# A change to a kernel

A Trainium2 kernel in raw Bass. Each change is traced through the code before it is run; then its result is given, and at the end why.

## The inputs

The reference program's inputs, by name, type and shape:

~~~text
x: float32 [8, 128, 128]
ctx_768: float32 [8, 128, 96]
L0_attn_W_in: float32 [128, 684]
L0_attn_W_out: float32 [256, 128]
L0_attn_dt_bias: float32 [4]
L0_attn_D_param: float32 [4]
L0_attn_Bn_g: float32 [64]
L0_attn_Bn_b: float32 [64]
L0_attn_Cn_g: float32 [64]
L0_attn_Cn_b: float32 [64]
L0_xattn_w_q: float32 [128, 1024]
L0_xattn_w_kv: float32 [96, 2048]
L0_xattn_w_out: float32 [1024, 128]
L0_xattn_b_out: float32 [128]
L0_ffn_w1: float32 [8, 512, 128]
L0_ffn_w2: float32 [8, 128, 256]
L0_ffn_router_w: float32 [8, 128]
L1_attn_W_qkv: float32 [384, 128]
L1_attn_b_qkv: float32 [384]
L1_attn_W_out: float32 [128, 128]
L1_attn_b_out: float32 [128]
L1_xattn_Wq: float32 [128, 1024]
L1_xattn_Wk: float32 [96, 1024]
L1_xattn_Wv: float32 [96, 1024]
L1_xattn_Wo: float32 [1024, 128]
L1_xattn_bo: float32 [128]
L1_xattn_q_down: float32 [128, 32]
L1_xattn_q_up: float32 [32, 1024]
L1_xattn_q_alpha: float32 [1]
L1_xattn_k_down: float32 [96, 32]
L1_xattn_k_up: float32 [32, 1024]
L1_xattn_k_alpha: float32 [1]
L1_xattn_v_down: float32 [96, 32]
L1_xattn_v_up: float32 [32, 1024]
L1_xattn_v_alpha: float32 [1]
L1_xattn_o_down: float32 [1024, 32]
L1_xattn_o_up: float32 [32, 128]
L1_xattn_o_alpha: float32 [1]
L1_xattn_Wk_ipa: float32 [96, 1024]
L1_xattn_Wv_ipa: float32 [96, 1024]
L1_ffn_w_router: float32 [128, 8]
L1_ffn_w_gating: float32 [128, 8]
L1_ffn_w_gate: float32 [8, 128, 512]
L1_ffn_w_up: float32 [8, 128, 512]
L1_ffn_w_down: float32 [8, 512, 128]
~~~

## The kernel

This version passes the check below. Parts that the changes do not touch are left out, as marked.

~~~python
from contextlib import ExitStack
import numpy as np
import concourse.bass as bass
from concourse import mybir
F32 = mybir.dt.float32
BF16 = mybir.dt.bfloat16
F32R = mybir.dt.float32r
ALU = mybir.AluOpType
ACT = mybir.ActivationFunctionType
AX = mybir.AxisListType.X
P = 128
NB = 8
# ... lines 13 to 22 left out
NE = 8
HALF = NB * P // 2
# ... lines 25 to 37 left out
    def wait(self, n=None):
# ... lines 39 to 197 left out
    upper, strict, after = (sb(n, [P, P]) for n in ("upper", "strict", "after"))
# ... lines 199 to 314 left out
class MixSteps:
    NI = NB * IPA
    def __init__(self, pg, ctx, start, last_banks):
        self.pg, self.w, self.start = pg, pg.cross_w[1], start
        (self.alpha_scaled, self.ready, self.read, self.added, self.zeroed, self.norm_order, self.var_ready, self.rstd_ready,
         self.xn_ready) = pg.sems("fl", "alpha_scaled ready read added zeroed norm_order var_ready rstd_ready xn_ready")
# ... lines 321 to 329 left out
        self.counter = {u: start.s_read if u[0] == "S" else self.added if u[0] in "qkvo" else self.read for u in uses}
        self.nth = {u: sum(self.counter[v] is self.counter[u] for v in uses[:i + 1]) for i, u in enumerate(uses)}
        self.before = {u: uses[i - 2] for i, u in enumerate(uses) if i >= 2 and u not in self.own_bank}
# ... lines 333 to 508 left out
    def vector_product(self, dve, c, h):
# ... lines 510 to 515 left out
        self.pg.nc.vector.scalar_tensor_tensor(self.half(c, h), self.bank(u)[0:rows, :], self.alpha[0:rows, m:m + 1], self.half(c, h),
                                               ALU.mult, ALU.add).then_inc(self.added, 1)
# ... lines 518 to 1047 left out
        before = {u: max([count[v] for v in uses[:i] if bank_of(v) == bank_of(u)], default=0) for i, u in enumerate(uses)}
# ... lines 1049 to 1530 left out
        self.before = {(u, b): ([v for v, c in last[:i] if c == b] or [None])[-1] for i, (u, b) in enumerate(last)}
# ... lines 1532 to 2107 left out
class FeedForward:
# ... lines 2109 to 2267 left out
    def tensor(self, pe, last_sum):
        pg, layer, nc, K, FT, EARLY, BK = self.pg, self.layer, self.pg.nc, self.K, self.FT, self.EARLY, self.BK
        PER, TB, F = 2 * FT, HALF // P, FT * P
# ... lines 2271 to 2298 left out
        def output(e, n):
            p = e % 2
            pe.wait_ge(h_done, PER * e + (n + 1) * FT)
            if e:
                pe.wait_ge(x_done, 2 * e - 1 + n)
            elif n:
                pe.wait_ge(lg_read, K)
            for b in range(TB):
                for t in range(FT):
                    mm = nc.tensor.matmul(y_ps[n][:, b * D:(b + 1) * D], h[n][:, t, b * P:(b + 1) * P],
                                          down[p][:, t, :], start=(t == 0), stop=(t == FT - 1))
            mm.then_inc(y_ready, 1)
# ... lines 2311 to 2336 left out
        for n in range(2):
            output(0, n)
        for e in range(1, NE):
# ... lines 2340 to 2350 left out
            for n in range(2):
                output(e, n)
    def scalar(self, act):
        pg, layer, nc, K, FT, EARLY, BK = self.pg, self.layer, self.pg.nc, self.K, self.FT, self.EARLY, self.BK
        PER, TB, F = 2 * FT, HALF // P, FT * P
# ... lines 2356 to 2403 left out
    def vector(self, dve):
        pg, layer, nc, K, FT, EARLY, BK = self.pg, self.layer, self.pg.nc, self.K, self.FT, self.EARLY, self.BK
        PER, TB, F = 2 * FT, HALF // P, FT * P
# ... lines 2407 to 2476 left out
class TransposedFeedForward(FeedForward):
    LAG = 3
    def __init__(self, pg, ctx, side):
        super().__init__(pg, 1, ctx, side)
        (self.d_high, self.d_low, self.high_done, self.split_done, self.out_done, self.scaled, self.added, self.cw_done,
         self.cwt_ready, self.cwt_copied, self.cw_out, self.cw_in_even, self.cw_in_odd, self.turned, self.out_in) = pg.sems("tf", (
            "down_high down_low h_high h_low out_done scaled added weights_done weights_transposed weights_copied "
            "weights_out even_weights_in odd_weights_in turned_back out_in"))
        self.PER, self.N = 2 * self.FT, NE * 2 * self.FT
    def late_buffers(self, ctx, side, o, qk, vo):
        FT, F = self.FT, self.FT * P
# ... lines 2488 to 2545 left out
    def sync(self, sp, early_ready, early_count):
# ... lines 2547 to 2551 left out
        def broadcast(e):
            if e >= 2:
                sp.wait_ge(self.scaled, 2 * e - 2)
            sp.dma_start(self.cw_all[e % 2], cw_dram[e].partition_broadcast(P)).then_inc((self.cw_in_even, self.cw_in_odd)[e % 2], 16)
# ... lines 2556 to 2571 left out
    def gpsimd(self, pool):
        nc, V = self.pg.nc, self.pg.nc.gpsimd
        def add(e, n):
            pool.wait_ge(self.scaled, 2 * e + n + 1)
            if e >= 2:
                pool.wait_ge(self.added, 2 * e + n - 3)
            acc = self.acc[:, HALF * n:HALF * (n + 1)]
            V.tensor_tensor(acc, acc, self.tmp[n], ALU.add).then_inc(self.added, 1)
        self.gpsimd_rstd(pool, NB - 1)
        for b in range(self.EARLY, NB):
            self.gpsimd_low(pool, b, self.late_copied, b - self.EARLY + 1)
        for e in range(1, NE):
            if e >= 2:
                add(e - 1, 0)
            if e + 1 < NE:
                self.weights_low(pool, e + 1)
                self.down_low(pool, e + 1)
            if e >= 2:
                add(e - 1, 1)
    def tensor(self, pe, last_sum):
        pg, nc, K = self.pg, self.pg.nc, self.K
        FT, PER, N, LAG, TB = self.FT, self.PER, self.N, self.LAG, HALF // P
        xs, (dh, dl) = self.xs, self.down_parts
        def hidden(i):
            e, n, t = self.split(i)
            p, cols = e % 2, slice(n * HALF, (n + 1) * HALF)
            if i % PER == 0:
                pe.wait_ge(self.w_low, e + 1)
            for g, ps in enumerate((self.gate_ps[i % 2], self.up_ps[i % 3])):
                if g == 0 and i >= 2:
                    pe.wait_ge(self.act_done, i - 1)
                if g == 1 and i >= 3:
                    pe.wait_ge(self.h_done, i - 2)
                for q, (wp, xp) in enumerate(((self.low, 0), (self.high, 1), (self.high, 0))):
                    mm = nc.tensor.matmul(ps[:, :], wp[p][:, g, t * P:(t + 1) * P], xs[xp][:, cols], start=(q == 0), stop=(q == 2))
            mm.then_inc(self.gu_ready, 1)
        def output(i):
            e, n, t = self.split(i)
            p = e % 2
            if i % PER == 0:
                pe.wait_ge(self.d_low, e + 1)
            if e and t == 0:
                pe.wait_ge(self.scaled, 2 * e - 1 + n)
            pe.wait_ge(self.split_done, i + 1)
            for q, (wp, hp) in enumerate(((dl, self.h_high), (dh, self.h_low), (dh, self.h_high))):
                mm = nc.tensor.matmul(self.y_ps[n][:, :], wp[p][:, t, :], hp[i % 4], start=(t == 0 and q == 0), stop=(t == FT - 1 and q == 2))
            mm.then_inc(self.out_done, 1)
        def logits():
            pe.wait_ge(self.router_in, 16 * K)
            pe.wait_ge(self.late_copied, 2)
            for b in range(NB):
                mm = nc.tensor.matmul(self.lg_ps[:, b * K * NE:(b + 1) * K * NE], self.xt[:, b, :], self.w_router[:, :], start=True, stop=True)
            mm.then_inc(self.lg_ready, 1)
        def transpose_weights(n):
            if n:
                pe.wait_ge(self.cwt_copied, 1)
            else:
                pe.wait_ge(self.cw_done, 1)
            for b in range(TB):
                mm = nc.tensor.transpose(self.cwt_ps[:, b * P:(b + 1) * P], self.cw[:, n * TB + b, :], pg.ident[:, :])
            mm.then_inc(self.cwt_ready, 1)
        def turn_back(m, part):
            b0, n = self.turns[m]
            for b in range(n):
                cols = slice((b0 + b) % TB * P, ((b0 + b) % TB + 1) * P)
                src = self.tmp[b0 // TB][:, cols] if part else self.acc[:, (b0 + b) * P:(b0 + b + 1) * P]
                mm = nc.tensor.matmul(self.turned_ps[m][:, b * P:(b + 1) * P], src, pg.ident[:, :], start=(part == 0 and b == 0),
                                      stop=(part == 1 and b == n - 1))
            return mm
        pe.wait_ge(self.low_ready, TB)
        hidden(0)
        hidden(1)
        pe.wait_ge(last_sum, 4)
        self.tensor_transpose(pe, NB - 2, self.xt_ps[0], self.xt_ready)
        hidden(2)
        pe.wait_ge(self.late_copied, 1)
        self.tensor_transpose(pe, NB - 1, self.xt_ps[1], self.xt_ready)
        hidden(3)
        logits()
        output(0)
        pe.wait_ge(self.low_ready, NB)
        for i in range(4, N):
            hidden(i)
# ... lines 2655 to 2670 stand in the diff
    def scalar(self, act):
        nc, N, PER = self.pg.nc, self.N, self.PER
        s, lg = self.s, self.lg
        def silu(i):
            act.wait_ge(self.gu_ready, i + 1)
            if i >= 4:
                act.wait_ge(self.split_done, i - 3)
            nc.scalar.activation(s[i % 4], self.gate_ps[i % 2][:, :], ACT.Silu).then_inc(self.act_done, 1)
        def high(i):
            act.wait_ge(self.h_done, i + 1)
            if i >= 4:
                act.wait_ge(self.out_done, i - 3)
            nc.scalar.copy(self.h_high[i % 4], s[i % 4]).then_inc(self.high_done, 1)
        def copy_late(b):
            self.scalar_copy(act, b, self.xt_ps[b - self.EARLY], self.xt_ready, b - self.EARLY + 1, self.late_copied)
        def copy_weights(n):
            act.wait_ge(self.cwt_ready, n + 1)
            nc.scalar.copy(self.cw_t[:, n * HALF:(n + 1) * HALF], self.cwt_ps).then_inc(self.cwt_copied, 1)
        silu(0)
        silu(1)
        copy_late(NB - 2)
        silu(2)
        high(0)
        copy_late(NB - 1)
        high(1)
        silu(3)
        high(2)
        for i in range(4, N):
            e, k = i // PER, i % PER
            silu(i)
            high(i - 1)
            if i == 4:
                act.wait_ge(self.sub_done, 1)
                nc.scalar.activation(lg[:, :, :, :], lg[:, :, :, :], ACT.Exp).then_inc(self.e_done, 1)
            if i in (6, 7):
                copy_weights(i - 6)
            if 0 < e < NE - 1 and k == 2:
                self.weights_high(act, e + 1)
            if 0 < e < NE - 1 and k == 4:
                self.down_high(act, e + 1)
        high(N - 1)
    def vector(self, dve):
        pg, V, K, N, FT, PER = self.pg, self.pg.nc.vector, self.K, self.N, self.FT, self.PER
        s, lg, mx, sm, pr, total = self.s, self.lg, self.mx, self.sm, self.pr, self.total
        o = Order(dve, self.order_sem)
        def product(i):
            dve.wait_ge(self.act_done, i + 1)
            V.tensor_tensor(s[i % 4], s[i % 4], self.up_ps[i % 3][:, :], ALU.mult).then_inc(self.h_done, 1)
        def low(i):
            dve.wait_ge(self.high_done, i + 1)
            V.tensor_tensor(self.h_low[i % 4], s[i % 4], self.h_high[i % 4], ALU.subtract).then_inc(self.split_done, 1)
        def scale(e, n):
            cols = slice(HALF * n, HALF * (n + 1))
            dve.wait_ge(self.out_done, PER * e + FT * (n + 1))
            dve.wait_ge((self.cw_in_even, self.cw_in_odd)[e % 2], 16 * (e // 2 + 1))
            if e >= 2:
                dve.wait_ge(self.added, 2 * (e - 2) + n + 1)
            V.tensor_tensor(self.tmp[n] if e else self.acc[:, cols], self.y_ps[n][:, :], self.cw_all[e % 2][:, cols],
# ... lines 2729 to 2734 stand in the diff
                                ALU.mult).then_inc(self.scaled, 1)
        def router_shift():
            dve.wait_ge(self.lg_ready, 1)
            src = self.lg_ps.rearrange("p (b k e) -> p b k e", b=NB, k=K)
            for k in range(K):
                V.tensor_scalar(lg[:, :, k, :], src[:, :, k, :], 10.0 if k else 1.0, None, ALU.mult).then_inc(self.lg_read, 1)
            dve.wait_ge(self.lg_read, K)
            o.after(V.tensor_reduce(mx[:, :, :], lg[:, :, :, :], AX, ALU.max))
            V.tensor_tensor(lg[:, :, :, :], lg[:, :, :, :], bc(mx[:, :, :].unsqueeze(3), [P, NB, K, NE]),
                            ALU.subtract).then_inc(self.sub_done, 1)
        def router_weights():
            dve.wait_ge(self.e_done, 1)
            both = pr[:, :, 0, :]
            o.after(V.tensor_reduce(sm[:, :, :], lg[:, :, :, :], AX, ALU.add))
            o.after(V.reciprocal(sm[:, :, :], sm[:, :, :]))
            o.after(V.tensor_tensor(pr[:, :, :, :], lg[:, :, :, :], bc(sm[:, :, :].unsqueeze(3), [P, NB, K, NE]), ALU.mult))
            o.after(V.tensor_tensor(both, both, pr[:, :, 1, :], ALU.mult))
            o.after(V.tensor_reduce(total[:, :], both, AX, ALU.add))
            o.after(V.tensor_scalar(total[:, :], total[:, :], 1e-9, None, ALU.add))
            o.after(V.reciprocal(total[:, :], total[:, :]))
            V.tensor_tensor(self.cw[:, :, :], both, bc(total[:, :].unsqueeze(2), [P, NB, NE]), ALU.mult).then_inc(self.cw_done, 1)
        def add_turned(m):
            b0, n = self.turns[m]
            dve.wait_ge(self.turned, m + 1)
            x = pg.x[:, b0:b0 + n, :].rearrange("p b d -> p (b d)")
            V.tensor_tensor(x, self.turned_ps[m][:, 0:n * P], x, ALU.add).then_inc(self.x_done, 1)
        self.vector_stats(dve, NB - 1)
        product(0)
        self.vector_apply(dve, NB - 1)
        for i in range(1, N):
            if i == N - 1:
                scale(NE - 1, 0)
            product(i)
            if i == 3:
                router_shift()
            low(i - 1)
            if i == 4:
                router_weights()
            if i in (10, 12):
                scale(0, i // 2 - 5)
            if i % FT == FT - 1 and PER + FT < i < N - 1:
                scale(*self.split(i - FT)[0:2])
        low(N - 1)
        add_turned(0)
        scale_last()
        for m in range(1, 3):
            add_turned(m)
def decoder(nc, a, out):
    with ExitStack() as ctx:
        early_ctx, cross0_ctx = ExitStack(), ExitStack()
        pg = Program(nc, ctx, early_ctx, cross0_ctx, a, out)
        with ExitStack() as fold_ctx:
            fold0 = FoldOutputs(pg, fold_ctx)
            setup(pg, fold0)
            ssm = state_space(pg, early_ctx, fold0)
        w0 = pg.cross_w[0]
        w0["q"], w0["k"] = (pg.sbuf(f"c0_{n}", [P if n == "q" else DC, INNER], ctx=cross0_ctx, side="right") for n in "qk")
        start = CrossStart(pg, 0, cross0_ctx, "right")
        state_space_mix(pg, start, *ssm)
        early_ctx.close()
        pg.recycle_sems()
        with ExitStack() as ffn_ctx:
            cross_attention(pg, 0, "right", FeedForward(pg, 0, ffn_ctx, "left"), start)
            cross0_ctx.close()
        image_weights(pg, ctx)
        start = CrossStart(pg, 1, ctx, "left")
        self_attention(pg, start)
        pg.recycle_sems()
        with ExitStack() as ffn_ctx:
            cross_attention(pg, 1, "left", TransposedFeedForward(pg, ffn_ctx, "right"), start)
_INS = [
    'x', 'ctx_768', 'L0_attn_W_in', 'L0_attn_W_out', 'L0_attn_dt_bias', 'L0_attn_D_param', 'L0_attn_Bn_g',
    'L0_attn_Bn_b', 'L0_attn_Cn_g', 'L0_attn_Cn_b', 'L0_xattn_w_q', 'L0_xattn_w_kv', 'L0_xattn_w_out',
    'L0_xattn_b_out', 'L0_ffn_w1', 'L0_ffn_w2', 'L0_ffn_router_w', 'L1_attn_W_qkv', 'L1_attn_b_qkv',
    'L1_attn_W_out', 'L1_attn_b_out', 'L1_xattn_Wq', 'L1_xattn_Wk', 'L1_xattn_Wv', 'L1_xattn_Wo', 'L1_xattn_bo',
    'L1_xattn_q_down', 'L1_xattn_q_up', 'L1_xattn_q_alpha', 'L1_xattn_k_down', 'L1_xattn_k_up',
    'L1_xattn_k_alpha', 'L1_xattn_v_down', 'L1_xattn_v_up', 'L1_xattn_v_alpha', 'L1_xattn_o_down',
    'L1_xattn_o_up', 'L1_xattn_o_alpha', 'L1_xattn_Wk_ipa', 'L1_xattn_Wv_ipa', 'L1_ffn_w_router',
    'L1_ffn_w_gating', 'L1_ffn_w_gate', 'L1_ffn_w_up', 'L1_ffn_w_down'
]
# ... lines 2815 to 2829 left out
~~~

## The check

Each version is built for the chip and then run in the instruction-level simulator with its race detector on. The run must end, and the outputs must be finite and agree with the reference within bounds. A version can fail by a data race, a semaphore race, a deadlock, NaN or inf, wrong values, a read of memory that it has not written, or a refusal by the build. The simulator fills memory that was never written with NaN and refuses most reads of bytes that still belong to an earlier tile.

## Change 1, to the kernel above

~~~diff
--- before.py
+++ after.py
@@ -2655,16 +2655,16 @@
             output(i - LAG)
             if i in (6, 7):
                 transpose_weights(i - 6)
+        output(N - 3)
         pe.wait_ge(self.added, 2 * (NE - 2) - 1)
         turn_back(0, 0)
-        output(N - 3)
         pe.wait_ge(self.scaled, 2 * NE - 1)
         turn_back(0, 1).then_inc(self.turned, 1)
-        output(N - 2)
+        for i in range(N - 2, N):
+            output(i)
         pe.wait_ge(self.added, 2 * (NE - 2))
         for m in range(1, 3):
             turn_back(m, 0)
-        output(N - 1)
         for m in range(1, 3):
             pe.wait_ge(self.scaled, 2 * NE - 1 + m)
             turn_back(m, 1).then_inc(self.turned, 1)
@@ -2729,6 +2729,8 @@
                             ALU.mult).then_inc(self.scaled, 1)
         def scale_last():
             dve.wait_ge(self.out_done, N)
+            dve.wait_ge((self.cw_in_even, self.cw_in_odd)[(NE - 1) % 2], 16 * ((NE - 1) // 2 + 1))
+            dve.wait_ge(self.added, 2 * (NE - 2))
             for m in range(2):
                 cols = slice(HALF // 2 * m, HALF // 2 * (m + 1))
                 V.tensor_tensor(self.tmp[1][:, cols], self.y_ps[1][:, cols], self.cw_all[(NE - 1) % 2][:, HALF:][:, cols],
~~~

### Trace

1. Hunks.
- PE tail: `output(N - 3)` moves ahead of the `added` wait and `turn_back(0, 0)`. `output(N - 1)` moves ahead of the second `added` wait and of `turn_back(1, 0)` and `turn_back(2, 0)`. Touched: `y_ps[1]`, `turned_ps[0..2]`, `acc`, `out_done`.
- DVE `scale_last`: adds waits on `cw_in_odd` and on `added`, before `tmp[1]` is written.

2. Counts. NE = 8, PER = 2·FT, N = 16·FT. The old waits were `added` 11, `scaled` 15, `added` 12, then `scaled` 16 and 17; the values are unchanged. Pool runs `add(e - 1, 0)` and `add(e - 1, 1)` for e = 2..7, so 12 increments: `add(1,0)` is 1, `add(6,0)` is 11, `add(6,1)` is 12. `2 * (NE - 2)` = 12 is reachable and means all adds are finished.

3. Does `scale_last` overwrite `tmp[1]` while Pool reads it? Formerly the PE waited for `added` 12 before `output(N - 1)`, so `out_done` N carried that order. Now `output(N - 1)` is issued before that wait, and the order is gone from `out_done`. The new line `dve.wait_ge(self.added, 2 * (NE - 2))` restores it: the 12th increment belongs to `add(6,1)`, the last Pool reader of `tmp[1]`. The overwrite stays behind the read.

4. The broadcast wait: (NE-1)%2 = 1 selects `cw_in_odd`, with value 16·(3+1) = 64. Odd broadcasts are e = 1, 3, 5, 7, four of 16 each, provided the omitted sync lines issue them all. `scale(7,0)` already waits for the same 64, so nothing new can block.

5. Does each moved output keep its operands ordered? `output(N - 3)` waits `split_done` N-2 and `output(N - 1)` waits `split_done` N, inside the function. Both accumulate into `y_ps[1]`; the group's t = 0 wait on `scaled` is inside its first output. Neither reads `acc` or `tmp`. The buffer reuse in `high` and `low` follows `out_done`, whose increments keep their order i = 0..N-1.

6. Are `turn_back` reads still covered? `turn_back(0, 0)` reads `acc` after `added` 11, which is `add(6,0)`, for the first half. `turn_back(0, 1)` reads `tmp[0]` after `scaled` 15. Scales for e = 0..6 give 14; the last loop one at i = N-1-FT gives split(N-1-2FT) = (6,1), and `scale(7,0)` is the 15th. Parts (1,0) and (2,0) still follow `added` 12; parts (1,1) and (2,1) wait for 16 and 17, the two halves of `scale_last`.

7. Can the chain lock? At i = N-1 the DVE runs `scale(7,0)`, needing `out_done` 7·PER+FT = N-FT and `added` 11. With FT = 4, consistent with scales of expert 0 placed at i = 10 and 12, outputs through N-5 suffice, all issued by the end of the PE loop. Then `product(N-1)` and `low(N-2)` give `split_done` N-1. The PE needs `split_done` N-2 for `output(N-3)`, from the earlier trip; then `scaled` 15, then `turned` 1, then `split_done` N-1 for `output(N-2)`. `high(N-1)` needs `out_done` N-4 and `h_done` N, both available; `low(N-1)` gives `split_done` N. `add_turned(0)` needs `turned` 1, already issued. `output(N-1)` follows without waiting for `added` 12. `scale_last` needs `out_done` N and `added` 12; `add(6,1)` needs `scaled` 14 and `added` 10. No edge returns.

8. PSUM: `turn_back(1, 0)` and `turn_back(2, 0)` can now overlap `scale_last` reading `y_ps[1]`. Could they share a bank? The allocation is left out. In the passing order, both were written with `start=True` while the `y_ps[1]` group was open; the Trainium skill on PSUM says such a start clears the bank's written-bits, so `output(N-1)` would have overwritten its sum. The printed passing code therefore requires separate banks. If `turned_ps` reuses gate or up banks, the writes now come later, behind `split_done` N-2 or N, hence behind more of their readers.

9. Same question for `turned_ps[0]`: it is written after `output(N-3)` instead of before, with `turn_back(0,1)` still completing it; no other start falls between the two parts now. `add_turned(0)` against parts (1,0) and (2,0) was unordered before as well: `turned` 1 preceded both in either version, so separate banks were already needed there.

10. Semaphores: `added` is only incremented by Pool in the printed class, in queue order with monotone waits and no clear; a second waiter adds no ambiguity. The new waits are sequencer waits, legal on the DVE.

11. Weighing: the riskiest new access is the `tmp[1]` write in `scale_last`, closed by the added `added` 12 wait. The overlap with `y_ps[1]` is second and rests on bank separation the former order needed. Forecast: the check should pass.

Verdict before the run: it passes the check (chance of passing: 93 in 100).

### Result

The version passed the check. It also gave the right result on a Trainium2 chip.

## Why change 1 passed

A near version failed with a data race:

~~~text
RaceCondition: Single-core race (core 0)
WRITE(sb_ca1_qt0) without proper synchronization with prior op READ(sb_ca1_qt0) which is Pool instruction #308, but this WRITE is only synchronized with Pool instructions through #307.
Prior Instruction I-5913 :  PL TensorTensor wait:S[tf_added]>=10 out=[dt.float32@sb_ca1_vo1_set+512:[[2080, 128], [1, 512]]] in=[dt.float32@sb_ca1_vo1_set+512:[[2080, 128], [1, 512]], dt.float32@sb_ca1_qt0_set+512:[[1024, 128], [1, 512]]] op=AluOpType.add  update:S[tf_added]++1
[cut]
~~~

From that version to this one:

~~~diff
--- before.py
+++ after.py
@@ -2730,4 +2730,6 @@
         def scale_last():
             dve.wait_ge(self.out_done, N)
+            dve.wait_ge((self.cw_in_even, self.cw_in_odd)[(NE - 1) % 2], 16 * ((NE - 1) // 2 + 1))
+            dve.wait_ge(self.added, 2 * (NE - 2))
             for m in range(2):
                 cols = slice(HALF // 2 * m, HALF // 2 * (m + 1))
~~~

The easiest place to break is the overwrite of `tmp[1]` in `scale_last`. The last Pool reader is `add(6,1)`, which waits `scaled` 14 and `added` 10 and makes the twelfth `added` increment. Before the change, the PE waited for `added` 12 ahead of `output(N - 1)`, so the DVE's wait for `out_done` N carried that order. The change issues `output(N - 1)` first, so `out_done` N now covers only `added` 11, which the PE awaits before `turn_back(0, 0)`.

`dve.wait_ge(self.added, 2 * (NE - 2))` puts the order back on the DVE itself. Without it the near version raced: its prior instruction I-5913 is the Pool add waiting `tf_added` >= 10, hence `add(6,1)`. The write was ordered only through Pool #307, not #308. The message does not print the writer; it is likely the first `tensor_tensor` of `scale_last`.

The other added line, for `cw_in_odd` at 64, repeats what `scale(NE - 1, 0)` already awaited on the same engine, so the `added` wait is the cure. The rule comes from the code and the message: a wait that another engine's chain supplied must be supplied anew when that chain is cut. The simulator and the chip both passed this version; the near version's run on a chip is not shown.

The trace in hindsight. The forecast was right. Step 3 decided it, by naming `add(6,1)` as the last reader and the new DVE wait as its replacement. The recounts hold: 12 Pool increments, 14 scales before `scale(7,0)`, 17 at the end, 64 for the odd broadcasts. Step 7 inferred FT = 4, step 4 assumed the omitted sync lines, and step 6 took the blocks of `turn_back(0, ...)` from `self.turns`, which is not printed. Step 8 inferred bank separation of `turned_ps` and `y_ps[1]` from the old order. The passing run meets no race or deadlock in those places.

To carry over. When an engine's wait is moved below an instruction whose completion another engine awaits, list the buffers that engine overwrites next and check that each earlier reader is still awaited, directly or through a remaining chain.
